# A change to a kernel

A Trainium2 kernel in raw Bass. Each change is traced through the code before it is run; then its result is given, and at the end why.

## The inputs

From the reference program:

~~~python
kernel_name = 'mk_recurrent_d4_jaxref_r8_c3e849'
~~~

The reference program's inputs, by name, type and shape:

~~~text
L0_attn_hidden_states: float32 [16, 256, 128]
L0_attn_alpha: float32 [1, 1, 128]
L0_attn_fc_w: float32 [128, 128]
L0_attn_fc_b: float32 [128]
L0_attn_fc_r_w: float32 [128, 128]
L0_attn_fc_r_b: float32 [128]
L0_attn_fc_i_w: float32 [128, 128]
L0_attn_fc_i_b: float32 [128]
L0_attn_fc_gate_w: float32 [128, 128]
L0_attn_fc_gate_b: float32 [128]
L0_attn_norm_w: float32 [128]
L0_attn_norm2_w: float32 [128]
L0_attn_mlp_gate_w: float32 [384, 128]
L0_attn_mlp_gate_b: float32 [384]
L0_attn_mlp_fc_w: float32 [384, 128]
L0_attn_mlp_fc_b: float32 [384]
L0_attn_out_w: float32 [128, 384]
L0_attn_out_b: float32 [128]
L0_ffn_wqkv: float32 [2, 128, 1536]
L0_ffn_q_scale: float32 [2, 64]
L0_ffn_k_scale: float32 [2, 64]
L0_ffn_wo: float32 [2, 512, 128]
L0_ffn_ln_g: float32 [2, 128]
L0_ffn_ln_b: float32 [2, 128]
L0_ffn_w1: float32 [2, 128, 682]
L0_ffn_b1: float32 [2, 682]
L0_ffn_w2: float32 [2, 341, 128]
L0_ffn_b2: float32 [2, 128]
L1_attn_w_attn: float32 [384, 128]
L1_attn_w_proj: float32 [128, 128]
L1_ffn_Wg: float32 [128, 8]
L1_ffn_bg: float32 [8]
L1_ffn_W1: float32 [8, 128, 512]
L1_ffn_b1: float32 [8, 512]
L1_ffn_W2: float32 [8, 512, 128]
L1_ffn_b2: float32 [8, 128]
L2_attn_Wqa: float32 [128, 64]
L2_attn_Wqb: float32 [64, 128]
L2_attn_Wkva: float32 [128, 32]
L2_attn_Wkvb: float32 [32, 64]
L2_attn_Wout: float32 [128, 128]
L2_attn_bout: float32 [128]
L2_ffn_W1: float32 [512, 128]
L2_ffn_b1: float32 [512]
L2_ffn_W2: float32 [128, 512]
L2_ffn_b2: float32 [128]
L3_attn_W_kv: float32 [128, 32]
L3_attn_g_kv: float32 [32]
L3_attn_W_kdec: float32 [32, 128]
L3_attn_W_vdec: float32 [32, 128]
L3_attn_W_q: float32 [128, 64]
L3_attn_W_qdec: float32 [64, 128]
L3_attn_W_krope: float32 [128, 512]
L3_attn_W_qrope: float32 [64, 512]
L3_attn_W_o: float32 [128, 128]
L3_ffn_w_freq_real: float32 [128, 128]
L3_ffn_w_freq_imag: float32 [128, 128]
L3_ffn_bias: float32 [128]
~~~

## The kernel

This version passes the check below. Parts that the changes do not touch are left out, as marked.

~~~python
from contextlib import ExitStack
import numpy as np
import concourse.bass as bass
from concourse import mybir
ALU = mybir.AluOpType
ACT = mybir.ActivationFunctionType
AX = mybir.AxisListType
F32 = mybir.dt.float32
BF16 = mybir.dt.bfloat16
I32, U32 = mybir.dt.int32, mybir.dt.uint32
P = 128
B, L = 16, 256
N = B * L
# ... lines 14 to 16 left out
H16, D8 = 16, 8
HP = H16 // 2
KEY_LAG, VALUE_LAG, VALUE_ROW, RING = 4, 6, 2, 4
# ... lines 20 to 23 left out
NEXP, EH = 8, 512
BIG = -1e30
CREDIT = 3
def const_cast():
    i = np.arange(P)
    ident = np.eye(P)
    causal = np.where(i[None, :] <= i[:, None], 0.0, BIG)
# ... lines 31 to 34 left out
    local_k0 = band(j, i[:, None])
    sel = np.zeros((P, H8 // 2, P))
# ... lines 37 to 45 stand in the diff
    return [("centre", np.eye(P) - 1.0 / P), ("mean", np.full((P, P), 1.0 / P)), ("block32", blk), ("identf", np.eye(P)),
            ("mean32", np.full((P, 32), 1.0 / 32)), ("ones", np.ones((P, P))),
# ... lines 48 to 57 left out
        both = -0.5 * np.concatenate([sign * a, a], 0).T
# ... lines 59 to 79 left out
def const_alibi():
# ... lines 81 to 86 left out
    hi = bf(v)
    mid = bf(v - hi)
    lo = v - hi - mid
    rows = np.stack([hi, mid, lo]).reshape(3, -1)
    ones = np.ones_like(rows)
    return np.concatenate([ones, -rows], 0), np.concatenate([rows, ones], 0)
def widths(parts):
    at, where = 0, {}
# ... lines 95 to 114 left out
W_MOEB = widths([("b1", NEXP * EH), ("b2", NEXP * P)])
# ... lines 116 to 120 left out
def pack(tile, where):
    def part(name, lo=0, n=None, rows=P):
        at, width = where[name]
# ... lines 124 to 128 left out
def at_least(eng, sem, value):
    if isinstance(value, int) and value <= 0:
        return
    eng.wait_ge(sem, value)
# ... lines 133 to 139 left out
def layer_norm(k, call, src, dst, shift=False, affine=None, gate=None, jobs=()):
    nc, s = k.nc, k.s
    base = call * NT
    cols = lambda t: slice(t * TILE, (t + 1) * TILE)
    places, bank, col = [], 6, 0
    for out, a, b in jobs:
        n = out.shape[-1]
        if col + n > TILE:
            bank, col = bank + 1, 0
# ... lines 149 to 151 left out
    with ExitStack() as ctx:
# ... lines 153 to 155 left out
        hs = ctx.enter_context(nc.sbuf_tensor(f"ln_hs{call}", [P, U, TILE], F32)) if shift else None
        block = ctx.enter_context(nc.Block())
        if shift or gate is not None:
            @block.gpsimd
            def _(pool):
                if shift:
                    rows = hs[64:128, :, :].rearrange("p u (b l) -> p (u b) l", l=L)
# ... lines 163 to 247 left out
def rms_norm(k, call, src, dst, weight, rows=P, mean="mean", before=None):
    nc, s = k.nc, k.s
    base = call * NT
    cols = lambda t: slice(t * TILE, (t + 1) * TILE)
# ... lines 252 to 260 left out
            def product(t):
                if before:
                    pe.wait_ge(s.rms_free, base + t + 1)
                    nc.tensor.matmul(k.ps[0:rows, t % U, :], before[0], before[1][:, cols(t)], start=True, stop=True
                                     ).then_inc(s.rms_product, 1)
# ... lines 266 to 301 left out
def feed_forward(k, call, units, src, chunks, gate_w, gate_b, value_w, value_b, out_w, out_b, resid, dst):
# ... lines 303 to 305 left out
    RH = 3 if value_w else 4
    with ExitStack() as ctx:
        gl = ctx.enter_context(nc.sbuf_tensor(f"ff_gl{call}", [P, RH, TILE], F32))
        hid = ctx.enter_context(nc.sbuf_tensor(f"ff_hid{call}", [P, RH, TILE], F32))
# ... lines 310 to 382 left out
def recurrent_mixer(k, w, work):
    nc, s = k.nc, k.s
    XN, S, Y = k.XN, k.S, k.Y
# ... lines 386 to 389 left out
    sp = outer.enter_context(nc.sbuf_tensor("mix_sp", [P, 6], F32))
# ... lines 391 to 486 left out
    first = 6
    last = first + (B - 1 - first) // slots * slots
# ... lines 489 to 495 left out
def done(i, lag):
    return min(max(i - lag + 1, 0), B) if isinstance(i, int) else i - lag + 1
def live(i, lag):
    return not isinstance(i, int) or 0 <= i - lag < B
LA_PAIRS = H8 // 2
LA_RING = 2
def local_attention(k, layer, w, rope, X0, Yd):
    nc, s, ps = k.nc, k.s, k.ps
    row0 = layer * B
    W65 = D64 + 1
    NS = 3
    HP8 = LA_PAIRS
    with ExitStack() as ctx:
# ... lines 509 to 523 left out
        nm = sb("nm", [P, 2, 2, HP8])
        nb = sb("nb", [P, 2, 2, HP8], BF16)
        m2 = sb("m2", [P, 2, P])
        mT = sb("mt", [P, NS, L], BF16)
        pr = sb("pr", [P, LA_RING, 2, 384])
        rec = sb("rec", [P, 2, 2])
        ot = sb("ot", [P, 2, HP8, P])
        oT = sb("oT", [P, HP8, L])
# ... lines 532 to 571 left out
            def product(i, n, p):
                if p == 0:
                    pe.wait_ge(s.la_shifted, 2 * (row0 + i + 1))
                at_least(pe, s.la_rot, 4 * (row0 + i) + p)
                t = p % 2
                nc.tensor.matmul(ps[:, 0, :], hs[:, n, t * P:(t + 1) * P], w("wq" if p < 2 else "wk"), start=True, stop=True
                                 ).then_inc(s.la_product, 1)
# ... lines 579 to 584 left out
                    m = nc.tensor.transpose(ps[:, 1, c * P:(c + 1) * P], qn[:, p % 2, c * P:(c + 1) * P], k.cf("identf"))
# ... lines 586 to 588 left out
            def scores(i, n, y):
                if y == 0:
                    pe.wait_ge(s.la_qk, 4 * (row0 + i + 1))
                at_least(pe, s.la_max, HP8 * (row0 + i) + y)
                for first, cols, lo, hi in ((0, 0, 0, P), (P, P, 64, L)):
                    for e in range(2):
                        q, kk = stack(n, 0, e, y), stack(n, 1, e, y)
                        nc.tensor.matmul(ps[:, 4 + e, cols:cols + hi - lo], q[:, first:first + P], kk[:, lo:hi],
                                         start=(cols == 0), stop=False, skip_group_check=True)
            def score_masks():
                for e in range(2):
                    nc.tensor.matmul(ps[:, 4 + e, 0:P], k.cb("ident"), k.cb("local_q0"), start=False, stop=False,
                                     skip_group_check=True)
                    m = nc.tensor.matmul(ps[:, 4 + e, P:P + 192], k.cb("ident"), k.cb("local_q1"), start=False, stop=True,
                                         skip_group_check=True)
                m.then_inc(s.la_score, 1)
            def keyed(i, n, y):
                if y == 0:
                    pe.wait_ge(s.la_mt, row0 + i + 1)
                at_least(pe, s.la_prob, HP8 * (row0 + i) + y)
                for keys, cols, lo, hi in ((P, 0, P, L), (0, P, 0, 192)):
                    for e in range(2):
                        q, kk = stack(n, 0, e, y), stack(n, 1, e, y)
                        nc.tensor.matmul(ps[:, 6 + e, cols:cols + hi - lo], kk[:, keys:keys + P], q[:, lo:hi],
                                         start=(cols == 0), stop=False, skip_group_check=True)
                for cols, lo, hi in ((0, P, L), (P, 0, 192)):
                    for e in range(2):
                        r = slice(64 * e, 64 * e + 64)
                        nc.tensor.matmul(ps[:, 6 + e, cols:cols + hi - lo], k.cb("sel", y * P, P)[r, :], mT[r, n, lo:hi],
                                         start=False, stop=False, skip_group_check=True)
            def keyed_masks():
                for e in range(2):
                    nc.tensor.matmul(ps[:, 6 + e, 0:P], k.cb("ident"), k.cb("local_k0", 0, P), start=False, stop=False,
                                     skip_group_check=True)
                    m = nc.tensor.matmul(ps[:, 6 + e, P:P + 192], k.cb("ident"), k.cb("local_k0"), start=False, stop=True,
                                         skip_group_check=True)
                m.then_inc(s.la_keyed, 1)
# ... lines 626 to 641 left out
                nc.tensor.matmul(ps[:, 2, :], hs[:, n, t * P:(t + 1) * P], w("wv"), start=True, stop=True
                                 ).then_inc(s.la_vprod, 1)
            def turn(i, half):
                b = row0 + i - 4
                pe.wait_ge(s.la_divided, 4 * b + 2 * (half + 1))
                at_least(pe, s.la_vread, 2 * (row0 + done(i - 1, 2)) + (half + 1 if live(i, 2) else 0))
                at_least(pe, s.la_turned, 2 * b + half)
                pe.nop(nofuse=True)
                for c in range(2):
                    for q in range(2):
                        at = c * L + q * P
                        m = nc.tensor.transpose(ps[:, 2, at:at + P], ot[:, q, 2 * half + c, :], k.cf("identf"))
                m.then_inc(s.la_turn, 1)
# ... lines 655 to 659 left out
                    m = nc.tensor.matmul(ps[:, 1, 0:L], w("wo", c * P, P), oT[:, c, :], start=(c == 0), stop=(c == 3))
# ... lines 661 to 667 left out
                    m = nc.tensor.transpose(ps[:, 1, q * P:(q + 1) * P], m2[:, q, :], k.cf("identf"))
# ... lines 669 to 701 left out
        def _(act):
            act.wait_ge(s.la_init, 4 * (layer + 1))
            def step(i, n):
                b = row0 + i
                for x in range(4):
# ... lines 707 to 718 left out
                    if live(i, row1):
                        p = (x - 1) % 4
                        r, nr = b - row1, (n - row1) % NS
# ... lines 722 to 748 left out
        def _(dve):
# ... lines 750 to 773 left out
            def negated(r):
# ... lines 775 to 778 left out
                to = m2[:].rearrange("p q (e c) -> p q e c", e=2)
# ... lines 780 to 794 left out
            def rotate(i, p):
# ... lines 796 to 800 left out
                to = heads(tb[:, p % 2, :])
# ... lines 802 to 809 left out
            def step(i, n):
                b = row0 + i
                for x in range(4):
                    if live(i, 5) and x == 1:
                        dve.wait_ge(s.la_out, b - 4)
                        cols = bass.ds((i - 5) * L, L)
                        nc.vector.tensor_tensor(Yd[:, cols], ps[:, 1, 0:L], X0[:, cols], ALU.add).then_inc(s.la_stored, 1)
# ... lines 817 to 828 left out
def attention(k, call, scale, stack_rows, rounds, product_at, value_from, value_w, out_w, out_b, make):
    nc, s, ps = k.nc, k.s, k.ps
    slots = 3
    row0 = call * B
    rd0, sd0, md0 = k.rounds, k.stack_dmas, k.max_dmas
    with ExitStack() as ctx:
        sb = lambda n, shape, dt=F32: ctx.enter_context(nc.sbuf_tensor(f"at{call}_{n}", shape, dt))
        a = Core()
        a.row0, a.rd0, a.slots = row0, rd0, slots
        make(a, sb)
# ... lines 839 to 845 stand in the diff
        V = sb("v", [P, slots, 2, 8, 64])
        m2 = sb("m2", [P, slots, 2, P])
        mh = sb("mh", [H16, L], a.dtype)
        ml = sb("ml", [H16, L], a.dtype) if split else None
        pr = sb("pr", [P, RING, 2, 384])
        raw = sb("raw", [P, 2, L])
# ... lines 852 to 858 stand in the diff
        block = ctx.enter_context(nc.Block())
        @block.sync
        def _(sp):
# ... lines 862 to 868 stand in the diff
                    at_least(sp, s.at_mrow, 16 * (md0 + nm * (i - 3)))
                    sp.nop(nofuse=True)
                    for part, t in ((0, mh), (1, ml)):
                        if t is not None:
                            for e in range(2):
                                r = 64 * e + stack_rows + part
# ... lines 875 to 895 stand in the diff
            rows_pipeline(sp, step, 5, slots)
        @block.gpsimd
        def _(pool):
            nc.gpsimd.memset(m2[:], 0.0).then_inc(s.at_init, 1)
# ... lines 900 to 904 left out
            def step(i, n):
                for x in range(HP):
                    a.pool_round(pool, i, n, x)
                r, nr = i + 1 - VALUE_ROW, (n + 1 - VALUE_ROW) % slots
                if live(i, VALUE_ROW - 1):
                    if live(i, VALUE_ROW - 1 + slots):
                        at_least(pool, s.at_vprod, row0 + r - slots + 1)
                    nc.gpsimd.tensor_copy(xv[:, nr, :], value_from[1][0:value_from[0], bass.ds(r * L, L)]
                                          ).then_inc(s.at_fetched, 1)
# ... lines 914 to 958 stand in the diff
                        m = nc.tensor.transpose(ps[:, 0, (2 * q + half) * P:(2 * q + half + 1) * P],
# ... lines 960 to 1013 stand in the diff
                if x == 0:
                    at_least(pe, s.at_raw, row0 + i)
                    pe.wait_ge(s.at_vread, row0 + i + 1)
                half, slot = x // 4, x // 2 % 2
                for q, cols, first in ((0, 0, 0), (1, 2 * P, P)):
                    for e in range(2):
                        j = 2 * e + x % 2
                        o = ps[32 * j:32 * j + 32, 1, half * L + first:(half + 1) * L]
                        m = nc.tensor.matmul(o, V[:, n, q, 4 * half + j, 24 * slot:24 * slot + 32], pr[:, x % RING, e, cols:cols + L - first],
                                             start=(q == 0 and slot == 0), stop=(q == 1 and slot == 1),
                                             skip_group_check=True)
                m.then_inc(s.at_attended, 1)
# ... lines 1026 to 1049 stand in the diff
                        if live(i, row):
                            values(i - row, (n - row) % slots, (x - VALUE_LAG) % HP)
                            values(i - row, (n - row) % slots, (x + 1 - VALUE_LAG) % HP)
            rows_pipeline(pe, step, 5, slots)
        @block.scalar
        def _(act):
            a.act_init(act)
# ... lines 1057 to 1063 stand in the diff
                    row = 3 + (x < KEY_LAG)
# ... lines 1065 to 1085 stand in the diff
                        act.wait_ge(s.at_vprod, r + 1)
# ... lines 1087 to 1094 stand in the diff
            nc.vector.memset(a.Ks[:], 1.0).then_inc(s.at_zeroed, 1)
            def step(i, n):
                b = row0 + i
                for x in range(HP):
                    if live(i, 2):
                        r = (n - 2) % slots
                        if isinstance(i, int) and i == 2 and x == 0:
                            dve.wait_ge(s.at_init, 4 * call + 1)
# ... lines 1103 to 1116 stand in the diff
                        dve.wait_ge(s.at_out, b - 4)
                        to = k.S[:, bass.ds((i - 5) * L, L)]
                        if out_b is None:
                            m = nc.vector.tensor_copy(to, ps[:, 0, 0:L])
# ... lines 1121 to 1127 stand in the diff
                        nc.vector.reciprocal(rec[:], each[:, :, 16:18]).then_inc(s.at_rec, 1)
                        dve.wait_ge(s.at_rec, b - 3)
                        wide = [P, 16, 2, D8]
                        nc.vector.tensor_tensor(ot[:].rearrange("p q (g s d) -> p (q g) s d", s=2, d=D8),
                                                each[:, :, 0:16].rearrange("p g (s d) -> p g s d", d=D8),
                                                rec[:].unsqueeze(3).to_broadcast(wide), ALU.mult).then_inc(s.at_divided, 1)
# ... lines 1134 to 1136 left out
def split_stacks(k, a, sb, name):
    nc, s = k.nc, k.s
    a.dtype = BF16
    a.parts = sb("parts", [P, 3, 2 * L], BF16)
    a.res = sb("res", [P, 2 * L])
# ... lines 1142 to 1153 stand in the diff
    a.scratch_stores, a.stack_loads = scratch_stores, stack_loads
    a.wait_parts = lambda sp, i: sp.wait_ge(s.at_parts, a.row0 + i + 1)
    def leading(act, i, src):
        at_least(act, s.at_scratch, 32 * (a.row0 + i))
        nc.scalar.copy(a.parts[:, 0, :], src).then_inc(s.at_hi, 1)
# ... lines 1159 to 1162 left out
    def middle(act, i):
        act.wait_ge(s.at_res, a.row0 + i + 1)
        nc.scalar.copy(a.parts[:, 1, :], a.res[:]).then_inc(s.at_mid, 1)
    def last(pool, i):
        pool.wait_ge(s.at_mid, a.row0 + i + 1)
        nc.gpsimd.tensor_tensor(a.parts[:, 2, :], a.res[:], a.parts[:, 1, :], ALU.subtract).then_inc(s.at_parts, 1)
    a.leading, a.rest, a.middle, a.last = leading, rest, middle, last
def alibi_attention(k, w, alibi):
    nc, s, ps = k.nc, k.s, k.ps
    def make(a, sb):
# ... lines 1173 to 1175 left out
        parts = [(j, c, slice(32 * j + 64 * c, 32 * j + 64 * c + 6)) for j in range(2) for c in range(2)]
# ... lines 1177 to 1184 left out
        def fill(sp):
            sp.wait_ge(s.alibi_cast, 1)
            for j, c, r in parts:
                sp.dma_start((a.Qs, a.Ks)[j][64 * c + 48:64 * c + 54, :, :],
                             rows16[r, :].unsqueeze(1).to_broadcast([6, a.slots, half])).then_inc(s.alibi_loaded, 16)
            sp.wait_ge(s.alibi_loaded, 128)
        a.fill_constant_rows = fill
        def cast(act):
            act.wait_ge(s.alibi_loaded, 64)
            nc.scalar.copy(rows16[:], k.Y[:, 0:half]).then_inc(s.alibi_cast, 1)
        a.act_init = cast
        def product(i, r):
            nc.tensor.matmul(ps[:, 0, 0:L], w("wq"), k.XN[:, bass.ds(i * L, L)], start=True, stop=True)
# ... lines 1198 to 1216 stand in the diff
        split_stacks(k, a, sb, "rope8")
        ta, tb, tq = sb("ta", [P, 2, L]), sb("tb", [P, 2, L]), sb("tq", [P, 2, L])
        a.load_constant_rows = a.fill_constant_rows = a.act_init = nothing
        def product(i, r):
            nc.tensor.matmul(ps[:, 0, 0:L], fold[:, 2 * r, :], k.XN[:, bass.ds(i * L, L)], start=True, stop=True)
            return nc.tensor.matmul(ps[:, 0, L:2 * L], fold[:, 2 * r + 1, :], k.XN[:, bass.ds(i * L, L)], start=True, stop=True)
        a.product = product
        def vector_round(dve, i, n, x):
            if x in (3, 4):
                r = x - 3
                dve.wait_ge(s.at_product, a.rd0 + 2 * i + r + 1)
                at_least(dve, s.at_sum, 2 * i + r - 1)
                nc.vector.tensor_tensor(ta[:, r, :], ps[:, 0, 0:L], w("cos"), ALU.mult)
                nc.vector.tensor_tensor(tb[:, r, :], ps[:, 0, L:2 * L], w("sin"), ALU.mult).then_inc(s.at_used, 1)
# ... lines 1231 to 1233 left out
        def pool_round(pool, i, n, x):
            if live(i, 0) and x in (4, 5):
                r = x - 4
                pool.wait_ge(s.at_used, a.rd0 + 2 * i + r + 1)
                at_least(pool, s.at_res, a.row0 + i)
                nc.gpsimd.tensor_tensor(tq[:, r, :], ta[:, r, :], tb[:, r, :], ALU.add).then_inc(s.at_sum, 1)
# ... lines 1240 to 1242 left out
        def act_round(act, i, n, x):
            if x == 5:
                act.wait_ge(s.at_sum, 2 * i + 2)
                a.leading(act, i, tq[:].rearrange("p a t -> p (a t)"))
# ... lines 1247 to 1256 stand in the diff
        qk = sb("parts", [P, 2, 5, L])
# ... lines 1258 to 1266 stand in the diff
        def wait_parts(sp, i):
            sp.wait_ge(s.at_content, i + 1)
            sp.nop(nofuse=True)
            sp.wait_ge(s.at_sum, 2 * B + 4 * (i + 1))
        a.wait_parts = wait_parts
        def product(i, r):
            x = k.XN[:, bass.ds(i * L, L)]
            o = ps[:, 4 + r % 2, :]
            if r == 0:
                nc.tensor.matmul(o[:, 0:L], fold[:, 0:P], x, start=True, stop=True)
                return nc.tensor.matmul(o[:, L:2 * L], w("kd", rows=32), kvn[0:32, bass.ds(i * L, L)], start=True, stop=True)
            c = (r - 1) % 2
            src = fold[:, P:5 * P] if r < 3 else w("kr")
            nc.tensor.matmul(o[:, 0:L], src[:, c * P:(c + 1) * P], x, start=True, stop=True)
            return nc.tensor.matmul(o[:, L:2 * L], src[:, (c + 2) * P:(c + 3) * P], x, start=True, stop=True)
        a.product = product
        def act_round(act, i, n, x):
            if x == 2:
                act.wait_ge(s.at_product, a.rd0 + 5 * i + 1)
                at_least(act, s.at_scratch, 32 * (a.row0 + i))
                nc.scalar.copy(qk[:, :, 0, :], ps[:, 4, :].rearrange("p (a t) -> p a t", a=2)).then_inc(s.at_content, 1)
        a.act_round = act_round
# ... lines 1289 to 1314 left out
def experts(k, wgate, weights, both):
    nc, s, ps = k.nc, k.s, k.ps
    NCH = N // P
    XT = NCH + NEXP - 1
    XN = k.XN
# ... lines 1320 to 1323 left out
    with ExitStack() as ctx:
        sb = lambda n, shape, dt=F32: ctx.enter_context(nc.sbuf_tensor(f"moe_{n}", shape, dt))
        bias = sb("bias", [P, W_MOEB[1]])
# ... lines 1327 to 1331 left out
        scores = sb("scores", [NEXP, N])
# ... lines 1333 to 1335 left out
        at = sb("at", [P, NCH, NEXP])
# ... lines 1337 to 1397 left out
                        m = nc.tensor.transpose(ps[:, 1 + t % 7, q * P:(q + 1) * P], XN[:, at_:at_ + P], k.cf("identf"))
# ... lines 1399 to 1403 left out
                nc.tensor.matmul(ps[:, 0, n:2 * n], k.cf("before"), flat, start=True, stop=True
                                 ).then_inc(s.moe_prefix, 1)
# ... lines 1406 to 1463 left out
        first = 4
# ... lines 1465 to 1525 left out
                        nc.tensor.transpose(ps[:, n, 0:P], xin[:, n, :], k.cf("identf")).then_inc(s.moe_turned, 1)
# ... lines 1527 to 1585 left out
                        m = nc.tensor.transpose(ps[:, t, q * P:(q + 1) * P], xs[:, 4 * t + q, :], k.cf("identf"))
# ... lines 1587 to 1593 left out
    nc, s, ps = k.nc, k.s, k.ps
# ... lines 1595 to 1599 left out
        hi = ctx.enter_context(nc.sbuf_tensor(f"tern_hi{call}", [P, n], F32))
# ... lines 1601 to 1624 left out
    nc, ps = k.nc, k.ps
    done = k.folds
# ... lines 1627 to 1642 left out
    nc, s, ps = k.nc, k.s, k.ps
    base = call * NT
    cols = lambda t: slice(t * TILE, (t + 1) * TILE)
# ... lines 1646 to 1668 left out
class Signals:
    def __init__(self, new):
# ... lines 1671 to 1746 left out
        self.la_turned = new("la_turned")
        self.la_out = new("la_out")
# ... lines 1749 to 1755 stand in the diff
        self.at_vprod = new("at_vprod")
        self.at_fetched = new("at_fetched")
        self.at_used = new("at_used")
        self.at_product = new("at_product")
        self.at_vread = new("at_vread")
        self.at_max = new("at_max")
        self.at_score = new("at_score")
        self.at_shift = new("at_shift")
        self.at_mh = new("at_mh")
        self.at_mt = new("at_mt")
        self.at_mrow = new("at_mrow")
        self.at_prob = new("at_prob")
        self.at_divided = new("at_divided")
        self.at_attended = new("at_attended")
        self.at_raw = new("at_raw")
        self.at_turn = new("at_turn")
        self.at_back = new("at_back")
        self.at_turned = new("at_turned")
        self.at_zeroed = new("at_zeroed")
        self.at_stored = new("at_stored")
        self.at_out = new("at_out")
# ... lines 1777 to 1814 left out
        self.fold = new("fold")
# ... lines 1816 to 1821 left out
def program(nc, x, cast, conf, rope0, alibi_q, alibi_k, l0a, l0f0, l0f1, l1, moe, moeb, l2, l3, out):
    with ExitStack() as ctx:
# ... lines 1824 to 1827 left out
        k.X, k.XN, k.S, k.Y = (sb(n, [P, N]) for n in ("x", "xn", "s", "y"))
# ... lines 1829 to 1831 left out
        k.cb, k.cf = pack(castt, CAST[0]), pack(conft, CONF[0])
        k.ps = ctx.enter_context(nc.psum_tensor("ps", [P, 8, TILE], F32))
        k.shifts = k.rounds = k.stack_dmas = k.max_dmas = k.folds = 0
        raw = k.Y[:, 0:CAST[1]]
        stack = ExitStack()
        with stack:
            new = lambda n, shape, dt=F32: stack.enter_context(nc.sbuf_tensor(n, shape, dt))
            f0, f1, r0 = new("w_l0f0", [P, W_L0F[1]]), new("w_l0f1", [P, W_L0F[1]]), new("w_l0t", [P, W_L0T[1]])
            with nc.sbuf_tensor("w_l0a", [P, W_L0A[1]], F32) as a0:
# ... lines 1841 to 1943 left out
        at, n = where[0][name]
# ... lines 1945 to 1949 left out
def chunked(a, rows=P):
# ... lines 1951 to 1954 left out
    out, at = [], 0
# ... lines 1956 to 1982 left out
        wq, wk, wv = np.split(a["wqkv"][l], 3, 1)
# ... lines 1984 to 1991 left out
    wq, wk, wv = np.split(a["w_attn"], 3, 0)
# ... lines 1993 to 2019 left out
~~~

## The check

Each version is built for the chip and then run in the instruction-level simulator with its race detector on. The run must end, and the outputs must be finite and agree with the reference within bounds. A version can fail by a data race, a semaphore race, a deadlock, NaN or inf, wrong values, a read of memory that it has not written, or a refusal by the build. The simulator fills memory that was never written with NaN and refuses most reads of bytes that still belong to an earlier tile. The race detector takes semaphore waits and drains, with what follows from them, as order. Queue order serves between TensorE's matmuls and transposes, except in the row-tile case below; on another engine it does not order a compute instruction's write after an earlier compute instruction's read, whatever the distance. It also counts as data races, when nothing orders them, two engines on one PSUM bank and 32-partition quadrant, reads included; two matmuls from different row tiles of one tiling mode into one bank and quadrant; and two Pool instructions in which different Q7 cores both read or both write the same 16 partitions, the cores being counted from each operand's start partition. A wait on an engine's compute instruction covers its earlier compute instructions. Most reads of SBUF or PSUM bytes last written under another tensor's name are refused, padding included.

## Change 1, to the kernel above

~~~diff
--- before.py
+++ after.py
@@ -37,9 +37,10 @@
     for r in range(0, P, 32):
         for y in range(H8 // 2):
             sel[r + y, y] = 1.0
+    crossed = [(name + "_x", np.roll(a, P // 2, 0)) for name, a in (("causal_q", causal), ("causal_k", causal.T))]
     parts = [("ident", ident), ("causal_q", causal), ("causal_k", causal.T), ("local_q0", local_q0),
              ("local_q1", local_q1), ("local_k0", local_k0), ("sel", sel.reshape(P, -1))]
-    return parts
+    return parts + crossed
 def const_f32():
     c = np.arange(P)
     blk = (c[:, None] // 32 == c[None, :] // 32).astype(np.float64)
@@ -839,7 +840,18 @@
         split = a.dtype == BF16
         nm = 4 if split else 2
         last = stack_rows + nm // 2
-        deep = 2 if split else 1
+        deep = split
+        def score_bank(n, x):
+            return 2 + 2 * ((n + 2 * x) % 3) if deep else 2
+        def keyed_bank(n, x):
+            return 2 + 2 * ((n + 2 * x + 1) % 3) if deep else 6
+        def until(i, x, first, back):
+            u = HP * i + x - first - back + 1
+            return HP * row0 + (min(max(u, 0), HP * B) if isinstance(i, int) else u)
+        def scored_until(i, x, back):
+            return until(i, x, 2 * HP, back)
+        def keyed_until(i, x, back):
+            return until(i, x, 3 * HP + KEY_LAG, back)
         xv = sb("xv", [value_from[0], slots, L])
         a.Qs = sb("qs", [P, slots, HP * L], a.dtype)
         a.Ks = sb("ks", [P, slots, HP * L], a.dtype)
@@ -852,7 +864,7 @@
         rec = sb("rec", [P, 16, 2])
         ot = sb("ot", [P, 2, P])
         oT = sb("oT", [P, L])
-        nst = len(a.stack_loads(0))
+        nst = len(a.stack_loads(0, 0))
         k.rounds += rounds * B
         k.stack_dmas += nst * B
         k.max_dmas += nm * B
@@ -862,7 +874,22 @@
             a.load_constant_rows(sp)
             sp.wait_ge(s.at_zeroed, call + 1)
             a.fill_constant_rows(sp)
+            def load_half(i, n, g):
+                r, nr = i - 1, (n - 1) % slots
+                sem = (s.at_stacked0, s.at_stacked1)[g]
+                if g == 0:
+                    sp.wait_ge(s.at_scratch, 32 * (row0 + r + 1))
+                    sp.nop(nofuse=True)
+                at_least(sp, sem, 16 * (sd0 + nst * r))
+                sp.nop(nofuse=True)
+                if live(i, 1 + slots):
+                    at_least(sp, s.at_keyed, HP * (row0 + r - slots) + HP // 2 * (g + 1))
+                    sp.nop(nofuse=True)
+                for dst, src in a.stack_loads(nr, g):
+                    sp.dma_start(dst, src).then_inc(sem, 16)
             def step(i, n):
+                if live(i, 1):
+                    load_half(i, n, 0)
                 if live(i, 3):
                     sp.wait_ge(s.at_mt, row0 + i - 2)
                     sp.nop(nofuse=True)
@@ -875,21 +902,14 @@
                                 sp.dma_start(a.Qs[r:r + 1, n, :].rearrange("o (h t) -> o h t", t=L),
                                              t[8 * e:8 * e + 8, :]).then_inc(s.at_mrow, 16)
                 if live(i, 1):
-                    r, nr = i - 1, (n - 1) % slots
-                    sp.wait_ge(s.at_scratch, 32 * (row0 + r + 1))
-                    sp.nop(nofuse=True)
-                    at_least(sp, s.at_stacked, 16 * (sd0 + nst * r))
-                    sp.nop(nofuse=True)
-                    if live(i, 1 + slots):
-                        at_least(sp, s.at_keyed, HP * (row0 + r - slots + 1))
-                        sp.nop(nofuse=True)
-                    for dst, src in a.stack_loads(nr):
-                        sp.dma_start(dst, src).then_inc(s.at_stacked, 16)
+                    load_half(i, n, 1)
                 if live(i, 0):
                     a.wait_parts(sp, i)
                     sp.nop(nofuse=True)
                     if live(i, slots):
-                        at_least(sp, s.at_stacked, 16 * (sd0 + nst * (i - slots + 1)))
+                        at_least(sp, s.at_stacked0, 16 * (sd0 + nst * (i - slots + 1)))
+                        sp.nop(nofuse=True)
+                        at_least(sp, s.at_stacked1, 16 * (sd0 + nst * (i - slots + 1)))
                         sp.nop(nofuse=True)
                     for dst, src in a.scratch_stores(n):
                         sp.dma_start(dst, src).then_inc(s.at_scratch, 16)
@@ -914,45 +934,48 @@
             rows_pipeline(pool, step, 5, slots)
         @block.tensor
         def _(pe):
-            def earlier(i, x):
+            def bank_free(i, x):
                 if not isinstance(i, int):
                     return
+                at_least(pe, s.at_divided, row0 + done(i - (x <= 6), 4))
                 at_least(pe, s.at_turned, row0 + done(i - (x <= 0), 5))
-                at_least(pe, s.at_mt, row0 + done(i - (x <= 1), 3))
+                at_least(pe, s.at_mt, row0 + done(i - (x <= 0), 3))
                 at_least(pe, s.at_stored, row0 + done(i - (x <= 2), 5))
-                at_least(pe, s.at_vread, row0 + done(i - (x <= 5), VALUE_ROW))
-                if deep == 2:
+                at_least(pe, s.at_vread, row0 + done(i - (x <= 2), VALUE_ROW))
+                if deep:
                     at_least(pe, s.at_used, rd0 + rounds * done(i - (x <= 4), 0))
             def product(i, n, r):
-                if deep == 2 and r == 0:
-                    earlier(i, 3)
+                if deep and r == 0:
+                    bank_free(i, 3)
                     at_least(pe, s.at_stored, row0 + done(i, 5))
-                at_least(pe, s.at_used, rd0 + rounds * i + (r if deep == 2 else max(r - 1, 0)))
+                    at_least(pe, s.at_vread, row0 + done(i, VALUE_ROW))
+                at_least(pe, s.at_used, rd0 + rounds * i + (r if deep else max(r - 1, 0)))
                 a.product(i, r).then_inc(s.at_product, 1)
             def shifts(i, n):
-                earlier(i, 1)
+                bank_free(i, 0)
+                at_least(pe, s.at_divided, row0 + done(i - 1, 4))
                 pe.wait_ge(s.at_max, HP * (row0 + i - 2))
-                at_least(pe, s.at_turned, row0 + done(i, 5))
                 pe.nop(nofuse=True)
                 for q in range(2):
-                    m = nc.tensor.transpose(ps[:, 0, q * P:(q + 1) * P], m2[:, n, q, :], k.cf("identf"))
+                    m = nc.tensor.transpose(ps[:, 0, L + q * P:L + (q + 1) * P], m2[:, n, q, :], k.cf("identf"))
                 m.then_inc(s.at_shift, 1)
             def value_rows(i, n):
-                earlier(i, 5)
+                bank_free(i, 2)
                 pe.wait_ge(s.at_fetched, row0 + done(i, VALUE_ROW))
-                if deep == 2:
+                at_least(pe, s.at_mt, row0 + done(i, 3))
+                pe.nop(nofuse=True)
+                for q in range(2):
+                    m = nc.tensor.matmul(ps[:, 0, L + q * P:L + (q + 1) * P], xv[:, n, q * P:(q + 1) * P], value_w,
+                                         start=True, stop=True)
+                m.then_inc(s.at_vprod, 1)
+            def turn(i):
+                bank_free(i, 6)
+                pe.wait_ge(s.at_raw, row0 + i - 3)
+                if deep:
                     at_least(pe, s.at_used, rd0 + rounds * done(i, 0))
                 else:
                     at_least(pe, s.at_stored, row0 + done(i, 5))
-                pe.nop(nofuse=True)
-                for q in range(2):
-                    m = nc.tensor.matmul(ps[:, 0, q * P:(q + 1) * P], xv[:, n, q * P:(q + 1) * P], value_w,
-                                         start=True, stop=True)
-                m.then_inc(s.at_vprod, 1)
-            def turn(i):
-                earlier(i, 7)
-                pe.wait_ge(s.at_raw, row0 + i - 3)
-                at_least(pe, s.at_vread, row0 + done(i, VALUE_ROW))
+                    at_least(pe, s.at_vread, row0 + done(i, VALUE_ROW))
                 pe.nop(nofuse=True)
                 for q in range(2):
                     for half in range(2):
@@ -960,54 +983,67 @@
                                                 raw[:, half, q * P:(q + 1) * P], k.cf("identf"))
                 m.then_inc(s.at_turn, 1)
             def turn_back(i):
-                earlier(i, 0)
+                bank_free(i, 0)
                 pe.wait_ge(s.at_divided, row0 + i - 4)
                 pe.nop(nofuse=True)
                 for q in range(2):
                     m = nc.tensor.transpose(ps[:, 0, q * P:(q + 1) * P], ot[:, q, :], k.cf("identf"))
                 m.then_inc(s.at_back, 1)
             def output(i):
-                earlier(i, 2)
+                bank_free(i, 2)
                 pe.wait_ge(s.at_turned, row0 + i - 4)
-                at_least(pe, s.at_mt, row0 + done(i, 3))
                 nc.tensor.matmul(ps[:, 0, 0:L], out_w, oT[:], start=True, stop=True).then_inc(s.at_out, 1)
             def stacks(n, x, e, rows):
                 r, c = slice(64 * e, 64 * e + rows), slice(x * L, (x + 1) * L)
                 return a.Qs[r, n, c], a.Ks[r, n, c]
+            def quarter_masks(bank, name):
+                for c in range(2):
+                    for e in range(2):
+                        r = slice(64 * e, 64 * e + 64)
+                        rows = k.cb(name if c == e else name + "_x")[r, :]
+                        out = ps[64 * c:64 * c + 64, bank + e, 0:3 * P].rearrange("p (b t) -> p b t", t=P)[:, 0:3:2, :]
+                        m = nc.tensor.matmul(out, k.cb("ident", 64 * e, 64)[r, :], rows.unsqueeze(1).to_broadcast([64, 2, P]),
+                                             start=False, stop=True, skip_group_check=True)
+                return m
             def scores(i, n, x):
-                u = HP * (row0 + i) + x
                 if x == 0:
-                    pe.wait_ge(s.at_stacked, 16 * (sd0 + nst * (i + 1)))
-                at_least(pe, s.at_max, u - deep + 1)
+                    pe.wait_ge(s.at_stacked0, 16 * (sd0 + nst * (i - 1)))
+                if x == HP // 2:
+                    pe.wait_ge(s.at_stacked1, 16 * (sd0 + nst * (i - 1)))
+                if deep:
+                    at_least(pe, s.at_prob, keyed_until(i, x, 2))
+                    if isinstance(i, int):
+                        at_least(pe, s.at_max, scored_until(i, x, 3))
+                else:
+                    at_least(pe, s.at_max, scored_until(i, x, 1))
+                bank = score_bank(n, x)
                 for block_q, cols, keys in ((0, 0, P), (P, P, 2 * P)):
-                    for e in range(2):
-                        q, kk = stacks(n, x, e, stack_rows)
-                        o = ps[:, 2 + 2 * (x % deep) + e, :]
-                        nc.tensor.matmul(o[:, cols:cols + keys], q[:, block_q:block_q + P], kk[:, 0:keys],
-                                         start=(cols == 0), stop=False, skip_group_check=True)
-            def masks(i, n, x):
-                for e in range(2):
-                    o = ps[:, 2 + 2 * (x % deep) + e, :]
-                    for cols in (0, 2 * P):
-                        m = nc.tensor.matmul(o[:, cols:cols + P], k.cb("ident"), k.cb("causal_q"), start=False,
-                                             stop=(cols > 0), skip_group_check=True)
-                m.then_inc(s.at_score, 1)
+                    for c in range(2):
+                        for e in range(2):
+                            q, kk = stacks((n - 2) % slots, x, e, stack_rows)
+                            nc.tensor.matmul(ps[64 * c:64 * c + 64, bank + e, cols:cols + keys],
+                                             q[:, block_q + 64 * c:block_q + 64 * c + 64], kk[:, 0:keys],
+                                             start=(cols == 0), stop=False, skip_group_check=True)
+                quarter_masks(bank, "causal_q").then_inc(s.at_score, 1)
             def keyed(i, n, x):
-                u = HP * (row0 + i) + x
-                if x == 0:
-                    pe.wait_ge(s.at_mrow, 16 * (md0 + nm * (i + 1)))
-                at_least(pe, s.at_prob, u)
+                row, p = 3 + (x < KEY_LAG), (x - KEY_LAG) % HP
+                if p == 0:
+                    pe.wait_ge(s.at_mrow, 16 * (md0 + nm * (i - row + 1)))
+                if deep:
+                    at_least(pe, s.at_max, scored_until(i, x, 1))
+                    if isinstance(i, int):
+                        at_least(pe, s.at_prob, keyed_until(i, x, 3))
+                else:
+                    at_least(pe, s.at_prob, keyed_until(i, x, 1))
+                bank = keyed_bank(n, x)
                 for keys, cols, first in ((0, 0, 0), (P, 2 * P, P)):
-                    for e in range(2):
-                        q, kk = stacks(n, x, e, last)
-                        nc.tensor.matmul(ps[:, 6 + e, cols:cols + L - first], kk[:, keys:keys + P], q[:, first:L],
-                                         start=(cols == 0), stop=False, skip_group_check=True)
-            def keyed_masks():
-                for e in range(2):
-                    for cols in (0, 2 * P):
-                        m = nc.tensor.matmul(ps[:, 6 + e, cols:cols + P], k.cb("ident"), k.cb("causal_k"), start=False,
-                                             stop=(cols > 0), skip_group_check=True)
-                m.then_inc(s.at_keyed, 1)
+                    for c in range(2):
+                        for e in range(2):
+                            q, kk = stacks((n - row) % slots, p, e, last)
+                            nc.tensor.matmul(ps[64 * c:64 * c + 64, bank + e, cols:cols + L - first],
+                                             kk[:, keys + 64 * c:keys + 64 * c + 64], q[:, first:L],
+                                             start=(cols == 0), stop=False, skip_group_check=True)
+                quarter_masks(bank, "causal_k").then_inc(s.at_keyed, 1)
             def values(i, n, x):
                 u = HP * (row0 + i) + x
                 pe.wait_ge(s.at_prob, u + 1)
@@ -1026,24 +1062,20 @@
             def step(i, n):
                 for x in range(HP):
                     if live(i, 2):
-                        scores(i - 2, (n - 2) % slots, x)
-                    row = 3 + (x < KEY_LAG)
-                    if live(i, row):
-                        keyed(i - row, (n - row) % slots, (x - KEY_LAG) % HP)
-                        keyed_masks()
-                    if live(i, 2):
-                        masks(i - 2, (n - 2) % slots, x)
+                        scores(i, n, x)
+                    if live(i, 3 + (x < KEY_LAG)):
+                        keyed(i, n, x)
                     if live(i, 5) and x == 0:
                         turn_back(i)
-                    if live(i, 3) and x == 1:
+                    if live(i, 3) and x == 0:
                         shifts(i, n)
                     if live(i, 5) and x == 2:
                         output(i)
-                    if live(i, 0) and x in product_at:
-                        product(i, n, product_at[x])
-                    if live(i, VALUE_ROW) and x == 5:
+                    if live(i, VALUE_ROW) and x == 2:
                         value_rows(i, (n - VALUE_ROW) % slots)
-                    if live(i, 4) and x == 7:
+                    for r in product_at.get(x, ()) if live(i, 0) else ():
+                        product(i, n, r)
+                    if live(i, 4) and x == 6:
                         turn(i)
                     if x % 2 == 0:
                         row = 3 + (x < VALUE_LAG)
@@ -1057,7 +1089,7 @@
             def step(i, n):
                 b = row0 + i
                 for x in range(HP):
-                    if live(i, 4) and x == (VALUE_LAG + 8) % HP:
+                    if live(i, 4) and x == 5:
                         act.wait_ge(s.at_attended, HP * (b - 3))
                         at_least(act, s.at_turn, b - 4)
                         nc.scalar.copy(raw[:].rearrange("p a t -> p (a t)"), ps[:, 1, :]).then_inc(s.at_raw, 1)
@@ -1065,21 +1097,20 @@
                     if live(i, row):
                         p = (x - KEY_LAG) % HP
                         u = HP * (b - row) + p
+                        at = keyed_bank(n, x)
                         act.wait_ge(s.at_keyed, u + 1)
                         at_least(act, s.at_attended, u - RING + 1)
-                        nc.scalar.activation(pr[:, p % RING, :, :], ps[:, 6:8, 0:384], ACT.Exp, scale=scale
+                        nc.scalar.activation(pr[:, p % RING, :, :], ps[:, at:at + 2, 0:384], ACT.Exp, scale=scale
                                              ).then_inc(s.at_prob, 1)
-                    if live(i, 0):
-                        a.act_round(act, i, n, x)
+                    if live(i, 3) and x == 0:
+                        act.wait_ge(s.at_shift, b - 2)
+                        at_least(act, s.at_mrow, 16 * (md0 + nm * (i - 3)))
+                        nc.scalar.copy(mh[:], ps[0:H16, 0, L:2 * L]).then_inc(s.at_mh if split else s.at_mt, 1)
                     if live(i, 5) and x == 0:
                         act.wait_ge(s.at_back, b - 4)
                         at_least(act, s.at_out, b - 5)
                         nc.scalar.copy(oT[:], ps[:, 0, 0:L]).then_inc(s.at_turned, 1)
-                    if live(i, 3) and x == 1:
-                        act.wait_ge(s.at_shift, b - 2)
-                        at_least(act, s.at_mrow, 16 * (md0 + nm * (i - 3)))
-                        nc.scalar.copy(mh[:], ps[0:H16, 0, 0:L]).then_inc(s.at_mh if split else s.at_mt, 1)
-                    if live(i, VALUE_ROW) and x == 5:
+                    if live(i, VALUE_ROW) and x == 2:
                         r = b - VALUE_ROW
                         if isinstance(i, int) and i == VALUE_ROW:
                             act.wait_ge(s.at_init, 4 * (call + 1))
@@ -1087,8 +1118,10 @@
                         if live(i, VALUE_ROW + slots):
                             at_least(act, s.at_attended, HP * (r - slots + 1))
                         to = V[:, (n - VALUE_ROW) % slots, :, :, :].rearrange("p q i (s c) -> p (q i s) c", c=32)
-                        nc.scalar.copy(to[:, :, 0:D8], ps[:, 0, 0:L].rearrange("p (g d) -> p g d", d=D8)
+                        nc.scalar.copy(to[:, :, 0:D8], ps[:, 0, L:2 * L].rearrange("p (g d) -> p g d", d=D8)
                                        ).then_inc(s.at_vread, 1)
+                    if live(i, 0):
+                        a.act_round(act, i, n, x)
             rows_pipeline(act, step, 5, slots)
         @block.vector
         def _(dve):
@@ -1103,14 +1136,14 @@
                         dve.wait_ge(s.at_score, HP * (b - 2) + x + 1)
                         if x == 0:
                             at_least(dve, s.at_shift, b - 1 - slots)
-                        m = 2 + 2 * (x % deep)
-                        nc.vector.tensor_reduce(m2[:, r, 0, x:16:8], ps[:, m:m + 2, 0:128], AX.X, ALU.max, negate=True)
-                        nc.vector.tensor_reduce(m2[:, r, 1, x:16:8], ps[:, m:m + 2, 128:384], AX.X, ALU.max, negate=True
+                        at = score_bank(n, x)
+                        nc.vector.tensor_reduce(m2[:, r, 0, x:16:8], ps[:, at:at + 2, 0:128], AX.X, ALU.max, negate=True)
+                        nc.vector.tensor_reduce(m2[:, r, 1, x:16:8], ps[:, at:at + 2, 128:384], AX.X, ALU.max, negate=True
                                                 ).then_inc(s.at_max, 1)
-                    if split and live(i, 3) and x == 1:
+                    if split and live(i, 3) and x == 0:
                         dve.wait_ge(s.at_mh, b - 2)
                         at_least(dve, s.at_mrow, 16 * (md0 + nm * (i - 3)))
-                        nc.vector.tensor_tensor(ml[:], ps[0:H16, 0, 0:L], mh[:], ALU.subtract).then_inc(s.at_mt, 1)
+                        nc.vector.tensor_tensor(ml[:], ps[0:H16, 0, L:2 * L], mh[:], ALU.subtract).then_inc(s.at_mt, 1)
                     if live(i, 0):
                         a.vector_round(dve, i, n, x)
                     if live(i, 5) and x == 2:
@@ -1121,7 +1154,7 @@
                         else:
                             m = nc.vector.tensor_scalar(to, ps[:, 0, 0:L], out_b, None, ALU.add)
                         m.then_inc(s.at_stored, 1)
-                    if live(i, 4) and x == 7:
+                    if live(i, 4) and x == 6:
                         dve.wait_ge(s.at_turn, b - 3)
                         at_least(dve, s.at_back, b - 4)
                         each = ps[:, 0, :].rearrange("p (g c) -> p g c", c=32)
@@ -1142,12 +1175,12 @@
     scr = nc.dram_tensor(f"scratch_{name}", (a.slots, 2, 3, P, L), BF16)
     def scratch_stores(n):
         return [(scr[n, j].rearrange("s p t -> p s t"), a.parts[:, :, j * L:(j + 1) * L]) for j in range(2)]
-    def stack_loads(n):
-        loads = []
+    def stack_loads(n, g):
+        loads, w = [], HP // 2 * L
         for e in range(2):
-            cols = slice(e * HP * L, (e + 1) * HP * L)
+            cols = slice((2 * e + g) * w, (2 * e + g + 1) * w)
             q, kk = (scr[n, j].rearrange("s (d h) t -> (s d) (h t)", h=H16)[:, cols] for j in range(2))
-            at = lambda stack, lo, hi: stack[64 * e + lo:64 * e + hi, n, :]
+            at = lambda stack, lo, hi: stack[64 * e + lo:64 * e + hi, n, g * w:(g + 1) * w]
             loads += [(at(a.Qs, 0, 24), q[0:24]), (at(a.Qs, 24, 40), q[0:16]), (at(a.Qs, 40, 48), q[0:8])]
             loads += [(at(a.Ks, 8 * j, 8 * j + 8), kk[8 * m:8 * m + 8]) for j, m in enumerate((0, 0, 0, 1, 1, 2))]
         return loads
@@ -1198,19 +1231,19 @@
             return nc.tensor.matmul(ps[:, 0, L:2 * L], w("wk"), k.XN[:, bass.ds(i * L, L)], start=True, stop=True)
         a.product = product
         def act_round(act, i, n, x):
-            if x == 3:
+            if x == 4:
                 act.wait_ge(s.at_product, a.rd0 + i + 1)
                 a.leading(act, i, ps[:, 0, :])
             if x == 5:
                 a.middle(act, i)
         a.act_round = act_round
         def vector_round(dve, i, n, x):
-            if x == 3:
+            if x == 4:
                 a.rest(dve, i, ps[:, 0, :]).then_inc(s.at_res, 1)
                 dve.wait_ge(s.at_res, a.row0 + i + 1)
                 nc.vector.sem_inc(s.at_used, 1)
         a.vector_round = vector_round
-    attention(k, 0, float(1 / np.sqrt(8.0)), 54, 1, {3: 0}, (P, k.XN), w("wv"), w("wo"), None, make)
+    attention(k, 0, float(1 / np.sqrt(8.0)), 54, 1, {4: (0,)}, (P, k.XN), w("wv"), w("wo"), None, make)
 def rope8_attention(k, w, fold):
     nc, s, ps = k.nc, k.s, k.ps
     def make(a, sb):
@@ -1247,10 +1280,10 @@
             if x == 6:
                 a.middle(act, i)
         a.act_round = act_round
-    attention(k, 1, float(D8 ** -0.5), 48, 2, {3: 0, 4: 1}, (P, k.XN), fold[:, 4, :], w("wo"), w("bo"), make)
+    attention(k, 1, float(D8 ** -0.5), 48, 2, {3: (0,), 4: (1,)}, (P, k.XN), fold[:, 4, :], w("wo"), w("bo"), make)
 def latent_attention(k, w, fold, kvn):
     nc, s, ps = k.nc, k.s, k.ps
-    PRODUCTS = {2: 0, 3: 1, 4: 2, 5: 3, 6: 4}
+    PRODUCTS = {2: (0, 1), 4: (2, 3), 6: (4,)}
     def make(a, sb):
         a.dtype = F32
         ta, tb = sb("ta", [P, 2, 2 * L]), sb("tb", [P, 2, 2 * L])
@@ -1258,9 +1291,10 @@
         scr = nc.dram_tensor("scratch_latent", (a.slots, 2, 5 * P, L), F32)
         def scratch_stores(n):
             return [(scr[n, j].rearrange("(c p) t -> p c t", p=P), qk[:, j, :, :]) for j in range(2)]
-        def stack_loads(n):
-            return [((a.Qs, a.Ks)[j][64 * e:64 * e + 40, n, :],
-                     scr[n, j].rearrange("(d h) t -> d (h t)", h=H16)[:, e * HP * L:(e + 1) * HP * L])
+        def stack_loads(n, g):
+            w = HP // 2 * L
+            return [((a.Qs, a.Ks)[j][64 * e:64 * e + 40, n, g * w:(g + 1) * w],
+                     scr[n, j].rearrange("(d h) t -> d (h t)", h=H16)[:, (2 * e + g) * w:(2 * e + g + 1) * w])
                     for j in range(2) for e in range(2)]
         a.scratch_stores, a.stack_loads = scratch_stores, stack_loads
         a.load_constant_rows = a.fill_constant_rows = a.act_init = nothing
@@ -1749,7 +1783,8 @@
         self.la_stored = new("la_stored")
         self.la_table = new("la_table")
         self.at_parts = new("at_parts")
-        self.at_stacked = new("at_stacked")
+        self.at_stacked0 = new("at_stacked0")
+        self.at_stacked1 = new("at_stacked1")
         self.at_scratch = new("at_scratch")
         self.at_keyed = new("at_keyed")
         self.at_init = new("at_init")
~~~

### Trace

1. Hunks in order.
- `const_cast`: adds `causal_q_x`, `causal_k_x` (rolled by 64 rows); `CAST` grows by 256 columns.
- `deep = split`; `score_bank`, `keyed_bank` rotate over bank pairs 2/3, 4/5, 6/7; `until` helpers.
- `nst` now counts one half.
- SP: `load_half` g=0,1 on `at_stacked0/1`; scratch store waits on both.
- PE: `earlier` becomes `bank_free`; `shifts` moves to x=0 and `value_rows` to x=2, both into `ps[:, 0, L:2L]`; `turn` moves to x=6.
- PE: `scores`, `keyed` become 64x64 quarter matmuls plus `quarter_masks`.
- ACT: raw copy at x=5, mh at x=0, V at x=2, `act_round` last.
- DVE: `score_bank`, ml at x=0, divide at x=6.
- `stack_loads(n, g)`; alibi product at x=4; latent `PRODUCTS` {2:(0,1), 4:(2,3), 6:(4,)}; new semaphores.

2. Quarter matmuls: do two row tiles meet in one bank and quadrant? Row tile e (partitions 64e) writes `bank + e`; column tile c writes partitions 64c. The masks read `ident[r]` and `rows` at 64e and also write `bank + e`. Pairs start at even banks, so e=0 always lands on 2, 4, 6 and e=1 on 3, 5, 7. No bank sees both row tiles.

3. Mask values. lhsT is `ident[64e:64e+64, 64e:64e+64]`, the 64 identity. Output row 64c+j needs `causal[64c+j]`. For c==e that is `causal[r]`. For c=1, e=0, `rolled[j] = causal[j-64 mod 128] = causal[64+j]`; for c=0, e=1, `rolled[64+j] = causal[j]`. Columns are blocks 0 and 2 (0:128, 256:384), as before. The Trainium skill, "PSUM — Partial Sum Buffer", states that a first matmul clears the bits only on the quadrants it writes. So `start=(cols == 0)` for c=1 leaves c=0's bits alone, the second block overwrites on clear bits, and the masks add. The values match the old masks.

4. Bank rotation, deep. With n = i mod 3 and t = 8i+x, 2t ≡ i+2x (mod 3), so the score pair is 2t mod 3 and the keyed pair 2t+1. The score at t shares its pair with keyed at t-2 (2t-3) and with the score at t-3. Keyed at t shares with the score at t-1 (2t-2 ≡ 2t+1) and keyed at t-3.
- `scored_until(i,x,1)` = t-16: the maxes through round t-1. `keyed_until(i,x,2)` = t-29: keyed index t-28, exps through t-2. Both direct waits are right.
- The t-3 waits, dropped for symbolic i, follow through: exp(t-2) waited on keyed(t-2), which waited on max(t-3); max(t-1) follows score(t-1), which waited on exp(t-3).
- i=2, x=3: t=19, `at_max` ≥ 1, the max of x=0, same pair. Tail i=18, x=0: clamps at 128. Line 486 gives `first = 6`; at i=6 nothing is negative.

5. Stack loads. At step i, row r=i-1 goes into slot r mod 3, after keyed of row r-3 = i-4, whose p=0..3 ran in step i-1 (count +4) and p=4..7 at x=0..3 of step i (count +8). PE waits `16*(sd0 + nst*(i-1))` for row i-2, which is rows+1 = i-1. Each semaphore has one row in flight thanks to `at_least(sp, sem, ...r)`. Half g covers x = 4g..4g+3, matching the column slices. The mrow DMA writes `Qs[r, n]` rows `stack_rows+part`, over all columns, in slot n (row i-3); the loads write slot n-1. SP order: half 0, then `at_mt` (PE shifts at x=0), then half 1 (keyed x≤3). PE needs `at_mrow` at x=4 and `at_stacked1` from the prior step. No cycle.

6. Bank 0, steady state (symbolic i, `bank_free` silent). PE order at x=0: `turn_back` (cols 0:L), `shifts` (L:2L).
- `turn_back` waits `at_divided` ≥ i-4, the divide of step i-1, which followed `turn`, which waited `at_used` (deep) or `at_stored`/`at_vread`. Closed.
- `shifts` waits `at_divided` done(i-1,4) and `at_max`. The removed wait is `at_least(pe, s.at_turned, row0 + done(i, 5))`. In `bank_free(i, 0)` the `at_turned` value is done(i-1,5), the earlier step, and only for integer i.
- So does the `shifts` write race ACT's `copy(oT[:], ps[:, 0, 0:L])`? ACT at x=0 first runs `act.wait_ge(s.at_shift, b - 2)` and the mh copy, then the oT copy. The wait on `at_shift` precedes the oT copy in ACT's stream, so shifts completes before oT is read. Steps with live(i,5) but not live(i,3) have no shifts. Closed by the reordering.

7. The same bank, ACT against DVE. With `split`, DVE runs at x=0:
`dve.wait_ge(s.at_mh, b - 2)` then `tensor_tensor(ml[:], ps[0:H16, 0, L:2 * L], mh[:], ...)`, a read of bank 0, quadrant 0.
ACT, right after the mh copy, runs `copy(oT[:], ps[:, 0, 0:L])`, a read of bank 0, all quadrants. Its waits are `at_back` ≥ b-4 and `at_out` ≥ b-5.
- `at_back` comes from `turn_back`, issued before `shifts`, so before ml can start.
- `at_out` b-5 is the output of step i-1.
- Neither follows ml of step i (`at_mt` = b-2). Conversely, DVE's waits before ml are `at_score`, `at_shift` (older), `at_mh` and `at_mrow`. `at_mh` covers the mh copy and earlier ACT work, not the later oT copy. `at_score` at x=0 is from `scores(i, n, 0)`, before `turn_back`. `at_mrow` for row i-4 is from step i-1.
In the old code oT was read at x=0, `shifts` waited on `at_turned`, and mh/ml came after at x=1. Now both reads are released by the mh copy. First case: alibi call (`split_stacks` sets BF16), i=5, where live(5,3) and live(5,5) both hold: ml reads partitions 0:16 of bank 0 while ACT reads partitions 0:128 of it. The Trainium skill, "PSUM — Partial Sum Buffer", states that a ScalarE read against a VectorE read on one bank and quadrant collides even at disjoint columns, and the check counts it as a data race. Nothing printed orders the pair.

8. A second such pair at x=2. PE runs `output` (0:L) then `value_rows` (L:2L). DVE reads `ps[:, 0, 0:L]` after `at_out`. `value_rows` waits `at_fetched`, `at_mt` and, for integer i, `at_stored` done(i-1,5); the wait on `at_stored` done(i,5) left it. So the `value_rows` write and ACT's V copy are unordered with DVE's store of step i on bank 0, unless DVE's x=2 wait helps: `at_score` for x=2 precedes `output`. It does not. This also starts at i=5, two rounds later, in every attention call.

9. Remaining places. Alibi's product at x=4 has r=0, so it waits `at_stored` and `at_vread` of step i. The raw copy at x=5 waits `at_attended` 8(b-3): values for p=6,7 of row i-4 run at x=4, and `turn` at x=6 waits `at_raw`. No cycle. The latent `vector_round` (lines 1289 on) is left out, so the new `PRODUCTS` pairing cannot be traced. SBUF growth is 256 bf16 columns. Whether the build accepts 64-column tiles with 54 or 56 rows and a broadcast moving operand is not shown; the start partitions 0 and 64 are legal tile positions.

10. Weighing. Masks, bank rotation and stack loads close. Steps 7 and 8 show two engines on bank 0, same quadrant, with no semaphore between them, on every schedule from i=5 of the first `attention` call. A build refusal of the new matmul shapes would come earlier but nothing printed forces it. The forecast is a data race, a PSUM bank conflict between ACT's oT copy and DVE's ml read.

Verdict before the run: it fails with a data race (chance of passing: 5 in 100).

### Result

The version failed with a data race.

~~~text
PsumBankConflict: PSUM bank conflict (core 0): DVE READ(ps) and the earlier Activation READ(ps) both use PSUM bank 0, partitions 0-31, and nothing orders them: the earlier instruction is Activation instruction #867 and engine DVE is only synchronized with Activation instructions through #866.
Prior Instruction I-15004 : ACT TensorCopy wait:S[at_back]>=1 out=[dt.float32@at0_oT_set:[[256, 128], [1, 256]]] in=[dt.float32@ps_set:[[4096, 128], [1, 256]]]  update:S[at_turned]++1
Current Instruction I-15567 : DVE TensorTensor wait:S[at_mrow]>=128 out=[dt.bfloat16@at0_ml_set:[[256, 16], [1, 256]]] in=[dt.float32@ps_set+256:[[4096, 16], [1, 256]], dt.bfloat16@at0_mh_set:[[256, 16], [1, 256]]] op=AluOpType.subtract  update:S[at_mt]++1
~~~

## Trying a fix

Step 7 found this: DVE's `ml` read, which waits `at_mrow` >= 128, is synchronized with Activation only through #866; Activation #867 is the `oT` copy. DVE must await `at_turned`. Step 8's pair is cured by running `value_rows` after `at_turned` and `output` after `at_vread`.

~~~diff
--- before.py
+++ after.py
@@ -964,4 +964,5 @@
                 pe.wait_ge(s.at_fetched, row0 + done(i, VALUE_ROW))
                 at_least(pe, s.at_mt, row0 + done(i, 3))
+                at_least(pe, s.at_turned, row0 + done(i, 5))
                 pe.nop(nofuse=True)
                 for q in range(2):
@@ -993,4 +994,5 @@
                 bank_free(i, 2)
                 pe.wait_ge(s.at_turned, row0 + i - 4)
+                at_least(pe, s.at_vread, row0 + done(i, VALUE_ROW))
                 nc.tensor.matmul(ps[:, 0, 0:L], out_w, oT[:], start=True, stop=True).then_inc(s.at_out, 1)
             def stacks(n, x, e, rows):
@@ -1070,8 +1072,8 @@
                     if live(i, 3) and x == 0:
                         shifts(i, n)
+                    if live(i, VALUE_ROW) and x == 2:
+                        value_rows(i, (n - VALUE_ROW) % slots)
                     if live(i, 5) and x == 2:
                         output(i)
-                    if live(i, VALUE_ROW) and x == 2:
-                        value_rows(i, (n - VALUE_ROW) % slots)
                     for r in product_at.get(x, ()) if live(i, 0) else ():
                         product(i, n, r)
@@ -1144,4 +1146,5 @@
                         dve.wait_ge(s.at_mh, b - 2)
                         at_least(dve, s.at_mrow, 16 * (md0 + nm * (i - 3)))
+                        at_least(dve, s.at_turned, row0 + done(i, 5))
                         nc.vector.tensor_tensor(ml[:], ps[0:H16, 0, L:2 * L], mh[:], ALU.subtract).then_inc(s.at_mt, 1)
                     if live(i, 0):
~~~

The `oT` copy now ends before the `ml` read, and ACT's V copy ends before `output` releases DVE's store. Each new wait names work of the same or an earlier round that PE has already fed, so no cycle appears, and `value_rows` never waits for the store behind `vector_round`. The left-out latent rounds and the quarter matmuls in later calls could still hide a second fault; passing is more likely than not. Chance of passing: 76 in 100.

The patched version passed the check.

The run confirms that the `ml` read behind `at_turned` passes; it was not run on a chip. The patch cures the fault and gives up two overlaps: `ml` with the `oT` copy, DVE's store with `value_rows` and the V copy. Step 8's hunks are not proven alone. "DVE must await": `oT` before `mh`, with `shifts` awaiting `at_turned`, would also order it. "never waits for the store": for integer `i`, `bank_free` awaits the previous step's store.

## Why change 1 failed

The rule is in the message and in the Trainium skill, "PSUM — Partial Sum Buffer": two engines on one bank and quadrant collide, reads included, even at disjoint columns. That page measures an error status and wrong read data, so on a chip both are to be expected when the reads overlap (not run).

Before the change, `shifts` waited `at_least(pe, s.at_turned, row0 + done(i, 5))`, so the mh copy and ml followed the oT copy.

The trace in hindsight. Step 7 decided it and named the reported pair at i=5.

One false detail, not affecting the verdict:
- Step 4, "Line 486 gives `first = 6`": line 486 is left out; `first = 6` is line 487. The head of the function that holds it is left out, so its use for this pipeline is unseen.

The "54 or 56 rows" of step 9 are those of the alibi call; rope8 uses 48 and 50.

The result shows that the build accepts the quarter matmuls. No run reported step 8's second pair; the printed lines bear it out, and the patched version orders it by running `value_rows` first and making `output` wait for the V copy. Step 9 left the latent `vector_round` untraced.

To carry over. When a change packs two results into different columns of one PSUM bank in the same round, list every TensorE, ScalarE and VectorE access to that bank and quadrant, reads and writes alike. Then find what orders each pair on different engines: a semaphore wait, or what follows from a chain of waits. A wait on one ScalarE instruction does not cover the next one.
